# A change to a kernel

A Trainium2 kernel in raw Bass. Each change is traced through the code before it is run; then its result is given, and at the end why.

## The inputs

The reference program's inputs, by name, type and shape:

~~~text
x: float32 [6250, 128]
src: int32 [100000]
dst: int32 [100000]
edge_attr_128: float32 [100000, 128]
L0_gnn_W1: float32 [256, 128]
L0_gnn_b1: float32 [128]
L0_gnn_W2: float32 [128, 128]
L0_gnn_b2: float32 [128]
L0_gnn_W3: float32 [128, 128]
L0_gnn_b3: float32 [128]
L0_gnn_ln_w: float32 [128]
L0_gnn_ln_b: float32 [128]
L1_gnn_Wq: float32 [2, 128, 128]
L1_gnn_bq: float32 [2, 128]
L1_gnn_Wk: float32 [2, 128, 128]
L1_gnn_bk: float32 [2, 128]
L1_gnn_Wv: float32 [2, 128, 128]
L1_gnn_bv: float32 [2, 128]
L1_gnn_Wo: float32 [2, 128, 128]
L1_gnn_bo: float32 [2, 128]
L1_gnn_Wpos: float32 [2, 128, 128]
L1_gnn_bpos: float32 [2, 128]
L1_gnn_Wdeg: float32 [2, 1, 128]
L1_gnn_bdeg: float32 [2, 128]
L1_gnn_ln1_g: float32 [2, 128]
L1_gnn_ln1_b: float32 [2, 128]
L1_gnn_ln2_g: float32 [2, 128]
L1_gnn_ln2_b: float32 [2, 128]
L1_gnn_W1: float32 [2, 128, 512]
L1_gnn_b1: float32 [2, 512]
L1_gnn_W2: float32 [2, 512, 128]
L1_gnn_b2: float32 [2, 128]
~~~

## The kernel

This version passes the check below. Parts that the changes do not touch are left out, as marked.

~~~python
from contextlib import ExitStack
import concourse.bass as bass
from concourse import mybir
ALU = mybir.AluOpType
ACT = mybir.ActivationFunctionType
AX_X = mybir.AxisListType.X
F32 = mybir.dt.float32
BF16 = mybir.dt.bfloat16
I32 = mybir.dt.int32
ENGINE = mybir.EngineType
P = 128
N, E, D = 6250, 100000, 128
HEADS, HD, LAYERS, FF = 8, 16, 2, 512
# ... lines 14 to 17 left out
NT = -(-N // P)
# ... lines 19 to 22 left out
RSQRT_SEED = float(0x5F3759DF)
# ... lines 24 to 26 left out
QUAD, QUADS = 4, 16
# ... lines 28 to 32 left out
KV_SLOTS = 32
# ... lines 34 to 39 left out
ES_EDGES = P * ES_SUB
ES_TILES = -(-E // ES_EDGES)
# ... lines 42 to 44 left out
ES_STEPS = ES_ROUNDS * ES_SLOTS
# ... lines 46 to 54 left out
UNIT, BUFS = 4, 4
UNITS = -(-NT // UNIT)
# ... lines 57 to 59 left out
DUO = 2
DUOS = -(-NT // DUO)
FULL = DUOS - 1
assert NT == FULL * DUO + 1
# ... lines 64 to 68 left out
for _j in range(FULL - 1):
    assert (_j + 1) * AT_MOST <= FULL * ((_j + LAG) * SPAN + UPDATE_SLOT - 2) * QUAD
class Table:
    def __init__(self, no, name, edges, tiles, steps, src):
        self.no, self.name, self.edges, self.tiles = no, name, edges, tiles
        self.chunks = -(-tiles // P)
        self.step_chunks = -(-steps // P)
        self.rows, self.steps = self.chunks * P, self.step_chunks * P
# ... lines 77 to 80 left out
def gnn_kernel(nc, A, out):
    x, src, dst, edge_attr = A["x"], A["src"], A["dst"], A["edge_attr_128"]
    ES = Table(0, "es", ES_EDGES, ES_TILES, ES_STEPS, False)
    AT = Table(1, "at", AT_EDGES, AT_TILES, AT_STEPS, True)
    TABLES = (ES, AT)
    ctx = ExitStack()
    with ctx:
        ctx.enter_context(nc.allow_non_contiguous_dma(reason="columns of indices and of small parameters"))
# ... lines 89 to 98 left out
        for T in TABLES:
# ... lines 100 to 111 left out
        minus_past = sb("minus_past", [P, 2])
# ... lines 113 to 116 left out
        es_start = sb("es_start", [1, ES.steps], I32)
        es_nt = sb("es_nt", [1, ES.steps], I32)
        at_nt = sb("at_nt", [1, AT.steps], I32)
        unit_base = sb("unit_base", [1, DUOS], I32)
# ... lines 121 to 134 left out
        bank = ctx.enter_context(nc.psum_tensor("bank", [P, 8, 512], F32))
# ... lines 136 to 154 left out
        es_dst = area.take(ES.steps * ES_SUB).rearrange("p (s j) -> p s j", j=ES_SUB)
# ... lines 156 to 158 left out
        for T in TABLES:
            late = T is AT
            T.ends = area.take(2 * T.chunks).bitcast(I32).rearrange("p (c w) -> p c w", w=2)
            T.ones_steps = area.take(T.chunks).bitcast(BF16).rearrange("p (c w) -> p c w", w=2)
            T.incl = area.take(T.chunks)
            T.done = area.take(T.chunks * T.steps // 2).bitcast(BF16).rearrange("p (c s) -> p c s", c=T.chunks)
            T.tile_i = area.take(T.step_chunks).bitcast(I32)
            T.start = area.take(T.step_chunks)
            T.off = area.take(T.step_chunks, late)
            T.step_id = area.take(T.step_chunks, late)
            T.ftile = area.take(T.step_chunks, late)
            T.ftile_i = area.take(T.step_chunks, late).bitcast(I32)
            T.nt_i = area.take(T.step_chunks, late).bitcast(I32)
            T.nt_nodes = area.take(T.step_chunks, late)
            T.step_rows = area.take(T.step_chunks * T.width, late).bitcast(I32).rearrange("p (k w) -> p k w", w=T.width)
            T.rel = area.take(T.step_chunks * T.edges, late).rearrange("p (k e) -> p k e", e=T.edges)
        pairs = area.take(2 * AT.step_chunks, 1).bitcast(I32).rearrange("p (k w) -> p k w", w=2)
        pairs_in_order = area.take(2 * AT.step_chunks, 1).bitcast(I32).rearrange("p (k w) -> p k w", w=2)
        order_i = area.take(AT.step_chunks, 1).bitcast(I32)
        order_f = area.take(AT.step_chunks, 1)
        quarter = area.take(AT.step_chunks, 1)
        per_unit = [area.take(DUOS, 1) for _ in range(8)]
        grid = [area.take(max(FULL, AT.step_chunks) * FULL, 1) for _ in range(2)]
# ... lines 182 to 185 left out
        step_id_i = area.take(AT.step_chunks).bitcast(I32)
# ... lines 187 to 199 left out
        bias_rest = [raw_a[l][0:3, :] for l in range(LAYERS)]
        bias_part = [raw_qkv[l].bitcast(BF16)[0:3, 0:3 * D] for l in range(LAYERS)]
# ... lines 202 to 211 left out
        for b, t in enumerate((DUO, DUO, 1)):
# ... lines 213 to 250 left out
        s_incl = sem("steps_summed")
        s_done = sem("done_marked")
# ... lines 253 to 269 left out
        s_ahead = sem("steps_ahead_counted")
        s_order = sem("order_ready")
        s_again = sem("rows_gathered_in_order")
        s_wprep = sem("weights_mixed")
# ... lines 274 to 281 left out
        es_added = sem("es_added")
        hist_oh = sem("hist_onehots_ready")
        hist_mm = sem("hist_counted")
        s_degdve = sem("degree_parts_ready")
        s_degpow = sem("degree_std_ready")
        block = ctx.enter_context(nc.Block())
        def column(a):
# ... lines 289 to 295 stand in the diff
            tiled = dst[0:(T.tiles - 1) * e].rearrange("(t e) -> t e", e=e)[:, 0:e:e - 1]
            final = dst[(T.tiles - 1) * e:E].rearrange("(o e) -> o e", o=1)
            c = T.chunks - 1
            return [(T.ends[:, i, :], tiled[i * P:(i + 1) * P, :]) for i in range(c)] + [
                (T.ends[0:tail - 1, c, :], tiled[full:, :]),
                (T.ends[tail - 1:tail, c, :], final[:, 0:E - (T.tiles - 1) * e:E - (T.tiles - 1) * e - 1])]
        def rows_parts(T):
# ... lines 303 to 317 left out
        for T in TABLES:
# ... lines 319 to 327 left out
        def act_prepare(act):
            act.wait_ge(s_const, 1)
            for o, i in rows_parts(ES):
# ... lines 331 to 346 left out
        def pool_load_layers(pool, part):
            loads = []
            for l in range(LAYERS):
                w = {k[len("L1_gnn_"):]: v[l] for k, v in A.items() if k.startswith("L1_gnn_")}
                loads += [(raw_qkv[l][:, i * D:(i + 1) * D], w[k]) for i, k in enumerate(("Wq", "Wk", "Wv"))]
                loads += [(raw_pos[l], w["Wpos"]), (w_o[l][:, :], w["Wo"]), (w_up[l][:, :], w["W1"]),
                          (w_down[l][:, :, :], w["W2"].rearrange("(k p) n -> p k n", p=P))]
                loads += [(bqkv_row[l][:, i * D:(i + 1) * D], w[k].rearrange("(o d) -> o d", o=1))
                          for i, k in enumerate(("bq", "bk", "bv"))]
                cols = [w["ln1_g"], w["ln1_b"], w["bpos"], w["bdeg"], w["Wdeg"].rearrange("o d -> (o d)"), w["ln2_g"], w["ln2_b"]]
                loads += [(cols_l[l][:, i:i + 1], column(c)) for i, c in enumerate(cols)]
                loads += [(cols_l[l][:, 7:7 + FF // P], w["b1"].rearrange("(k p) -> p k", p=P)),
                          (rows_l[l][:, 0, :], w["bo"].partition_broadcast(P)),
                          (rows_l[l][:, 1, :], w["b2"].partition_broadcast(P))]
            n = -(-len(loads) // LOAD_PARTS)
            for o, i in loads[part * n:(part + 1) * n]:
                pool.dma_start(o, i).then_inc(s_wl, 16)
        def pool_prepare(pool):
# ... lines 365 to 374 left out
            pool.iota(step_id_i, [[P, AT.step_chunks]], base=0, channel_multiplier=1)
            pool.iota(node_id_i, [[P, NT]], base=0, channel_multiplier=1).then_inc(s_iota, 1)
            pool.wait_ge(s_const, 1)
            pool.affine_select(out=tri, in_=tri, pattern=[[1, P]], compare_op=ALU.is_ge, fill=0.0, base=0, channel_multiplier=-1)
            pool.affine_select(out=ident[:, :], in_=ident[:, :], pattern=[[1, P]], compare_op=ALU.is_equal, fill=0.0, base=0,
                               channel_multiplier=-1).then_inc(s_identity, 1)
        def pool_gather_rows(pool, T, chunks):
            pool.wait_ge(s_rows[T.name], n_rows[T.name])
            pool.wait_ge(s_tile_i, T.no + 1)
            for k in chunks:
# ... lines 385 to 389 left out
        def pool_gather_pairs(pool, chunks):
            pool.wait_ge(s_pairs_out, 16)
            pool.wait_ge(s_order, 1)
            for k in chunks:
                pool.indirect_dma_start(pairs_in_order[:, k, :], None, pairs_dram,
                                        bass.IndirectOffsetOnAxis(order_i[:, k:k + 1], 0)).then_inc(s_pairs_in, 16)
        def pool_gather_in_order(pool, chunks):
            pool.wait_ge(s_pairs_in, 16 * AT.step_chunks)
            for k in chunks:
# ... lines 399 to 401 left out
        def link(dve, ins):
            chain[0] += 1
            ins.then_inc(s_dve, 1)
            dve.wait_ge(s_dve, chain[0])
        def dve_prepare(dve):
# ... lines 407 to 413 left out
            dve.tensor_copy(iota_s, iota_i)
            dve.tensor_copy(iota_n[:, :], iota_i[:, 0:P])
            for T in TABLES:
                dve.tensor_copy(T.step_id, step_id_i[:, 0:T.step_chunks])
            dve.tensor_scalar(node_mask[:, :], node_id_i, float(N), None, ALU.is_lt)
            for i in range(2):
                dve.tensor_scalar(minus_past[:, i:i + 1], node_id_i[:, 0:1], float(i + 1), -1.0, ALU.is_ge, ALU.mult)
# ... lines 421 to 427 stand in the diff
            dve.wait_ge(s_issued, 1)
            dve.wait_ge(s_src, 16)
            dve.tensor_scalar(src_i[:, 1, :], src_i[:, 0, :], SHIFT, None, ALU.arith_shift_right)
            link(dve, dve.tensor_scalar(src_i[:, 0, :], src_i[:, 0, :], P - 1, None, ALU.bitwise_and))
            dve.tensor_copy(src_lo, src_i[:, 0, :])
            link(dve, dve.tensor_copy(src_hi, src_i[:, 1, :]))
            dve_node_tiles(dve, ES)
            dve_relative(dve, ES)
            dve.wait_ge(s_relt, 1)
            dve.tensor_copy(es_nt[:, :], row_of(TILE_BANK)).then_inc(s_es_nt, 1)
            dve.tensor_copy(es_dst.rearrange("p (k s) j -> p k s j", s=P),
                            bank[:, 6:8, :].rearrange("p b (j s) -> p b s j", s=P)).then_inc(s_tab, 1)
        START_BANK, TILE_BANK = 4, 5
        def row_of(b):
            return bank[0:1, b, 0:ES.steps]
        def dve_steps(dve, T):
            dve.wait_ge(s_ends[T.name], n_ends(T))
# ... lines 445 to 456 stand in the diff
            dve.tensor_copy(T.off, sums[:, :, 1])
            if T is ES:
                dve.tensor_scalar(T.start, sums[:, :, 0], float(T.edges), float(T.last_start), ALU.mult, ALU.min).then_inc(s_start, 1)
            dve.tensor_scalar(T.tile_i, sums[:, :, 0], float(T.rows - 1), None, ALU.min).then_inc(s_tile_i, 1)
        def dve_node_tiles(dve, T):
            dve.wait_ge(s_got[T.name], 16 * T.step_chunks)
            link(dve, dve.tensor_scalar(T.ftile_i, T.step_rows[:, :, T.width - 1], SHIFT, None, ALU.arith_shift_right))
            link(dve, dve.tensor_tensor(T.ftile, T.ftile_i, T.off, ALU.subtract))
            link(dve, dve.tensor_tensor(T.ftile, T.ftile, T.step_id, ALU.add))
            link(dve, dve.tensor_scalar(T.ftile, T.ftile, 0.0, float(NT - 1), ALU.max, ALU.min))
        def dve_relative(dve, T):
            if T is AT:
                dve.tensor_copy(T.nt_i, T.ftile)
            link(dve, dve.tensor_scalar(T.nt_nodes, T.ftile, float(P), None, ALU.mult))
            for k in range(T.step_chunks):
                rel = T.nt_nodes[:, k:k + 1]
                if T is ES:
                    last = dve.tensor_scalar(T.rel[:, k, :], T.step_rows[:, k, 0:T.edges], rel, None, ALU.subtract)
# ... lines 475 to 479 left out
        AHEAD_BANK = 2
        def dve_count_steps(dve):
            dve_node_tiles(dve, AT)
            dve.tensor_copy(pairs[:, :, 0], AT.tile_i)
            dve.tensor_copy(pairs[:, :, 1], AT.ftile).then_inc(s_pairs, 1)
            before = grid[0][:, 0:FULL * AT.step_chunks].rearrange("p (u k) -> p u k", u=FULL)
            link(dve, dve.tensor_scalar(quarter, AT.ftile, 1.0 / DUO, None, ALU.mult))
            link(dve, dve.tensor_tensor(before, quarter.unsqueeze(1).to_broadcast([P, FULL, AT.step_chunks]),
                                        iota_n[:, 1:DUOS].unsqueeze(2).to_broadcast([P, FULL, AT.step_chunks]), ALU.is_lt))
            dve.tensor_reduce(per_unit[0][:, 0:FULL], before, AX_X, ALU.add).then_inc(s_pairs, 1)
# ... lines 490 to 496 stand in the diff
                return a.unsqueeze(1).to_broadcast([P, n, FULL])
# ... lines 498 to 526 stand in the diff
            if what == 0:
                return bank[:, T.no, 0:T.chunks]
            return bank[:, T.no, 16:16 + 2 * T.step_chunks].rearrange("p (k w) -> p k w", w=2)
        QS = 1.0 / float(HD) ** 0.5
        W_BANK, REL_BANK, SRC_BANK, DEG_BANK = 1, 3, 1, 7
        SUM_AT = (0, 64)
        REL_CHUNKS = (range(0, 4), range(4, AT.step_chunks))
        def dve_weights(dve, n):
            if n == 0:
                dve.wait_ge(s_wl, 16 * WL_LOADS)
                for l in range(LAYERS):
                    c = cols_l[l]
                    dve.tensor_tensor(raw_pos[l], raw_pos[l], ident[:, :], ALU.add)
                    link(dve, dve.tensor_tensor(c[:, 2:3], c[:, 2:3], c[:, 3:4], ALU.add))
                    for i, k in enumerate((1, 2, 4)):
                        last = dve.tensor_copy(bc_l[l][:, i, :], c[:, k:k + 1].to_broadcast([P, P]))
                    last.then_inc(s_wprep, 1)
            if n == 1:
                for l in range(LAYERS):
                    b = bank[:, W_BANK + l, :]
                    dve.wait_ge(s_wmm, 1 + l)
                    dve.tensor_copy(pos_t[l], b[:, 0:P])
                    dve.tensor_scalar(wdeg_bc[l][:, 0:D], b[:, P:P + D], QS, None, ALU.mult)
                    dve.tensor_copy(wdeg_bc[l][:, D:3 * D], b[:, P + D:P + 3 * D]).then_inc(s_wprep, 1)
            if n == 2:
                for l in range(LAYERS):
                    a, c = bank[:, W_BANK + l, 0:3 * D], cols_l[l]
                    dve.wait_ge(s_wmm, 3 + l)
                    dve.tensor_copy(raw_a[l], a)
                    dve.tensor_scalar(w_qkv[l][:, 0:D], a[:, 0:D], c[:, 0:1], QS, ALU.mult, ALU.mult)
                    dve.tensor_scalar(w_qkv[l][:, D:3 * D], a[:, D:3 * D], c[:, 0:1], None, ALU.mult)
                    dve.tensor_tensor(b_up[l][:, :], bank[:, W_BANK + l, 3 * D:3 * D + FF // P], c[:, 7:11], ALU.add).then_inc(s_wprep, 1)
                    dve.tensor_scalar(w_up[l][:, :], w_up[l][:, :], c[:, 5:6], None, ALU.mult)
            if n == 3:
                for l in range(LAYERS):
                    b = bank[:, W_BANK + l, 0:3 * D]
# ... lines 563 to 578 stand in the diff
        def dve_attention_table(dve, n):
            rel, source = (bank[:, b:b + 2, :].rearrange("p b c -> p (b c)") for b in (REL_BANK, SRC_BANK))
            if n == 0:
                dve.wait_ge(s_again, 16 * AT.step_chunks)
                link(dve, dve.tensor_copy(AT.ftile, pairs_in_order[:, :, 1]))
                dve_relative(dve, AT)
            if n == 1:
                lo, hi = REL_CHUNKS[0].start * P, REL_CHUNKS[0].stop * P
                dve.wait_ge(s_relt, 2)
                dve.tensor_copy(at_negdst[:, lo:hi], rel[:, 0:hi - lo]).then_inc(s_tab, 1)
            if n == 2:
                lo, hi = REL_CHUNKS[1].start * P, REL_CHUNKS[1].stop * P
                dve.wait_ge(s_relt, 3)
                dve.tensor_copy(at_negdst[:, lo:hi], rel[:, 0:hi - lo]).then_inc(s_tab, 1)
                dve.wait_ge(s_relt, 4)
                dve.tensor_copy(at_src[:, :], source[:, 0:AT.steps]).then_inc(s_tab, 1)
# ... lines 595 to 603 left out
        def pe_steps(pe, T):
            pe.wait_ge(s_steps, T.no + 1)
            last = pe.matmul(small(T, 0), tri, T.ones_steps[:, :, 1], start=True, stop=T.chunks == 1, skip_group_check=True)
            for c in range(T.chunks - 1):
                last = pe.matmul(small(T, 0)[:, c + 1:], ones_b, T.ones_steps[:, c:c + 1, 1].to_broadcast([P, T.chunks - 1 - c]),
                                 start=False, stop=c == T.chunks - 2, skip_group_check=True)
            last.then_inc(s_incl, 1)
        def pe_tiles(pe, T):
            pe.wait_ge(s_done, T.no + 1)
            for k in range(T.step_chunks):
                for c in range(T.chunks):
                    last = pe.matmul(small(T, 1)[:, k, :], T.done[:, c, k * P:(k + 1) * P], T.ones_steps[:, c, :],
                                     start=c == 0, stop=c == T.chunks - 1)
            last.then_inc(s_tile, 1)
        def pe_prepare(pe):
            def columns_to_row(b, columns):
                for k in range(ES.step_chunks):
                    last = pe.transpose(bank[0:1, b, k * P:(k + 1) * P], columns[:, k:k + 1], ident[:, :])
                return last
            pe.wait_ge(s_identity, 1)
            pe_steps(pe, ES)
            pe_tiles(pe, ES)
            pe.wait_ge(s_start, 1)
            columns_to_row(START_BANK, ES.start).then_inc(s_start_row, 1)
            pe.wait_ge(s_rel, 1)
            columns_to_row(TILE_BANK, ES.ftile)
            for k in range(ES.step_chunks):
                for j in range(ES_SUB):
                    last = pe.transpose(bank[:, 6 + k, j * P:(j + 1) * P],
                                        ES.rel[:, k, :].rearrange("s (p j) -> s p j", j=ES_SUB)[:, :, j], ident[:, :])
            last.then_inc(s_relt, 1)
        def pe_weights(pe, n):
            for l in range(LAYERS):
                b = bank[:, W_BANK + l, :]
                pe.wait_ge(s_wprep, 1 + 2 * n + l)
                if n == 0:
                    pe.transpose(b[:, 0:P], raw_pos[l], ident[:, :])
                    last = pe.matmul(b[:, P:P + 3 * D], bc_l[l][:, 2, :], raw_qkv[l], start=True, stop=True)
                if n == 1:
                    pe.matmul(b[:, 0:3 * D], pos_t[l], raw_qkv[l], start=True, stop=True)
                    for k in range(FF // P):
                        last = pe.matmul(b[:, 3 * D + k:3 * D + k + 1], w_up[l][:, k * P:(k + 1) * P], cols_l[l][:, 6:7], start=True, stop=True)
                if n == 2:
                    pe.matmul(b[:, 0:3 * D], bc_l[l][:, 1, :], raw_qkv[l], start=True, stop=False)
                    pe.matmul(b[:, 0:3 * D], ones_f[0:1, :], bqkv_row[l], start=False, stop=False)
                    last = pe.matmul(b[:, 0:3 * D], bc_l[l][:, 0, :], raw_a[l], start=False, stop=True)
                last.then_inc(s_wmm, 1)
        def pe_attention_table(pe, n):
            def rows(b, source, chunks):
                for i, k in enumerate(chunks):
                    last = pe.transpose(bank[:, b + i // 4, i % 4 * P:(i % 4 + 1) * P], source[:, k, :], ident[:, :])
                last.then_inc(s_relt, 1)
            if n == 0:
                pe.wait_ge(s_rel, 2)
                rows(REL_BANK, AT.rel, REL_CHUNKS[0])
            if n == 1:
                pe.wait_ge(s_tab, 2)
                rows(REL_BANK, AT.rel, REL_CHUNKS[1])
                pe.wait_ge(s_wprep, 3 * LAYERS + 1)
                rows(SRC_BANK, src_f, range(AT.step_chunks))
# ... lines 664 to 672 left out
        def sp_edge_sums(sp):
            sp.wait_ge(s_start_in, 1)
            def body(i, first, last):
# ... lines 676 to 678 left out
                for n in range(ES_SLOTS if last else 2 * ES_SLOTS):
                    if not first:
                        sp.wait_ge(es_summed, (i - 1) * 2 * ES_SLOTS + n + 1)
                    sp.dma_start(es_attr[:, n // ES_SLOTS, n % ES_SLOTS, :, :],
                                 edge_attr[bass.ds(starts[n], ES_EDGES), :].rearrange("(p j) d -> p j d", j=ES_SUB)
                                 ).then_inc(es_in[n], 16)
            body(0, True, False)
# ... lines 686 to 692 stand in the diff
            for n, (lo, hi) in enumerate(zip(stops, stops[1:])):
                if n:
                    between(lo)
                with eng.Fori(lo, hi) as i:
                    body(i, False, False)
            body(ES_BODIES - 1, False, True)
        def act_edge_sums(act):
# ... lines 700 to 712 left out
            def body(i, first, last):
# ... lines 714 to 722 left out
        def pool_edge_sums(pool):
            pool.wait_ge(s_tab, 1)
            def body(i):
                for m in range(i * 2, min(i * 2 + 2, ES_ROUNDS - 1)):
                    h = m % 2
                    for s in range(POOL_SLOTS):
                        if m >= 2:
                            pool.wait_ge(es_summed, (m - 2) * ES_SLOTS + s + 1)
                        for j in range(ES_SUB):
                            one = pool.tensor_scalar(es_sel[:, h, s, j, :], iota_n[:, :], es_dst[:, m * ES_SLOTS + s, j:j + 1], None, ALU.is_equal)
                        one.then_inc(es_sel_pool, 1)
# ... lines 734 to 758 stand in the diff
                body(i)
        def pe_edge_sums(pe):
            def body(i, first, last_body):
                for h in range(2):
                    m = i * 2 + h
                    for s in range(0 if last_body and h == 1 else ES_SLOTS):
                        pe.wait_ge(es_in[h * ES_SLOTS + s], 16 * (i + 1))
# ... lines 766 to 773 left out
                        if not (first and h == 0):
# ... lines 775 to 777 left out
                                             start=j == 0, stop=j == ES_SUB - 1)
                        last.then_inc(es_summed, 1)
                    pe.wait_ge(hist_oh, m + 1)
                    for c in range(HIST_ROUND):
                        last = pe.matmul(bank[:, 0, 0:NT], oh_lo[h][:, :, c], oh_hi[h][:, c, :], start=first and h == 0 and c == 0,
                                         stop=last_body and h == 1 and c == HIST_ROUND - 1, skip_group_check=True)
                    last.then_inc(hist_mm, 1)
# ... lines 785 to 798 stand in the diff
            def codes_of(codes, m):
                return codes[:, bass.ds(m * HIST_ROUND, HIST_ROUND)]
            def low_one_hots(m, h):
                return dve.tensor_tensor(oh_lo[h], hist_iota[0:HIST_ROWS, :, :],
                                         codes_of(src_lo, m).unsqueeze(1).to_broadcast([HIST_ROWS, P, HIST_ROUND]), ALU.is_equal)
            def high_one_hots(m, h):
                return dve.tensor_tensor(oh_hi[h], tile_iota[0:HIST_ROWS, 0:NT].unsqueeze(1).to_broadcast([HIST_ROWS, HIST_ROUND, NT]),
                                         codes_of(src_hi, m).unsqueeze(2).to_broadcast([HIST_ROWS, HIST_ROUND, NT]), ALU.is_equal)
            def select(m, h, s):
                if not (isinstance(m, int) and m < 2):
                    dve.wait_ge(es_summed, (m - 2) * ES_SLOTS + s + 1)
                dve.tensor_tensor(es_sel[:, h, s, :, :], iota_n[:, :].unsqueeze(1).to_broadcast([P, ES_SUB, P]),
                                  es_dst[:, bass.ds(m * ES_SLOTS + s, 1), :].rearrange("p s j -> p (s j)").unsqueeze(2)
                                  .to_broadcast([P, ES_SUB, P]), ALU.is_equal).then_inc(es_sel_dve, 1)
            def body(i, first, last):
# ... lines 814 to 816 left out
                def add(m, h, s):
                    dve.wait_ge(es_summed, m * ES_SLOTS + s + 1)
                    if not (first and h == 0 and s == 0):
# ... lines 820 to 822 left out
                for h in range(1 if last else 2):
                    m = i * 2 + h
                    if not (first and h == 0):
# ... lines 826 to 832 left out
                    for s in range(2, ES_SLOTS):
                        add(m, h, s)
            low_one_hots(0, 0)
            high_one_hots(0, 0).then_inc(hist_oh, 1)
            dve.wait_ge(s_es_nt, 1)
            dve.wait_ge(s_agg, 1)
            def between(i):
# ... lines 840 to 856 stand in the diff
            dve.tensor_tensor(deg_tmp[:, :], deg[:, :], node_mask[:, :], ALU.mult).then_inc(s_degdve, 1)
        def dve_degree_mean(dve):
            link(dve, dve.tensor_reduce(stat[:, 0:1], bank[:, DEG_BANK, SUM_AT[0]:SUM_AT[0] + NT], AX_X, ALU.add))
            link(dve, dve.tensor_scalar(stat[:, 1:2], stat[:, 0:1], 1.0 / N, None, ALU.mult))
            link(dve, dve.tensor_scalar(deg[:, :], deg[:, :], stat[:, 1:2], None, ALU.subtract))
            link(dve, dve.tensor_tensor(deg[:, :], deg[:, :], node_mask[:, :], ALU.mult))
            dve.tensor_tensor(deg_tmp[:, :], deg[:, :], deg[:, :], ALU.mult).then_inc(s_degdve, 1)
        def dve_degree_variance(dve):
            link(dve, dve.tensor_reduce(stat[:, 2:3], bank[:, DEG_BANK, SUM_AT[1]:SUM_AT[1] + NT], AX_X, ALU.add))
            dve.tensor_scalar(stat[:, 3:4], stat[:, 2:3], 1.0 / (N - 1), None, ALU.mult).then_inc(s_degdve, 1)
        def dve_degree(dve):
# ... lines 868 to 870 left out
            dve.tensor_scalar(deg[:, :], deg[:, :], stat[:, 6:7], None, ALU.mult).then_inc(s_wprep, 1)
# ... lines 872 to 878 left out
        def rstd_steps(k):
            return (f"rstd{k}", f"shift{k}")
        def each(name, n):
            return tuple(f"{name}{k}" for k in range(n))
# ... lines 883 to 895 left out
        class Unit:
# ... lines 897 to 902 left out
            def nodes(self, buf, lo=0, hi=D):
                return buf[:, bass.ds(self.base, self.t), lo:hi]
            def rows(self, d):
                if d.shape[0] == N and isinstance(self.base, int) and self.base == NT - 1:
                    return d[(NT - 1) * P:N, :].rearrange("(t p) c -> p t c", t=1), LAST_ROWS
                return d[bass.ds(self.base * P, self.t * P), :].rearrange("(t p) c -> p t c", p=P), P
# ... lines 909 to 929 left out
        def dense_done(eng):
            for b in range(BUFS):
                units = range(b, UNITS, BUFS)
                for who in ("pe", "act", "dve", "pool"):
                    eng.wait_ge(step_sem[who, b], sum(len(steps_of(who, unit_tiles(n))) for n in units))
                for name, n in TRANSFERS.items():
                    eng.wait_ge(move_sem[name, b], 16 * n * len(units))
# ... lines 937 to 965 left out
        def pool_dense(pool):
            def rstd(u, k):
                neg_mean, var_eps, factor, shift = stat_rows(u)
# ... lines 969 to 971 left out
                pool.tensor_tensor(shift, factor, neg_mean, ALU.mult).then_inc(unit_sem("pool", u), 1)
# ... lines 973 to 995 left out
        def pe_dense(pe):
# ... lines 997 to 1019 left out
            def mlp_step(a, c, d, e):
# ... lines 1021 to 1026 left out
                if e and isinstance(e.base, int) and e.base == 0:
                    pe.wait_ge(s_wprep, 6 + LAYERS)
# ... lines 1029 to 1044 left out
        def act_dense(act):
            def move(u, side, dest, func=ACT.Copy, **kw):
                act.activation(dest[:, 0:u.cols], bank[:, 2 * u.b + side, 0:u.cols], func, **kw).then_inc(unit_sem("act", u), 1)
            def normalise(u, k, rows, dest, func=ACT.Identity):
                _, _, factor, shift = stat_rows(u)
                act.wait_ge(*done("pool", f"shift{k}", u))
                for t in range(u.t):
                    last = act.activation(dest[u.b][:, t, :], rows[u.b][:, t, :], func, bias=shift[:, t:t + 1], scale=factor[:, t:t + 1])
# ... lines 1053 to 1087 left out
        def dve_dense(dve):
# ... lines 1089 to 1113 left out
            def loop_logits(u):
# ... lines 1115 to 1119 left out
                count(u, dve.tensor_reduce(raw, z[u.b][:, 0:u.t, :].rearrange("p t (h c) -> p (t h) c", h=HEADS), AX_X, ALU.add))
                dve.wait_ge(*done("dve", "logit", u))
                count(u, dve.tensor_tensor(number, raw, raw, ALU.is_equal))
# ... lines 1123 to 1153 left out
        def scale_steps(k):
            return (f"bn{k}", f"mean{k}", f"var{k}", f"seed{k}") + tuple(
                f"{what}{k}_{n}" for n in range(NEWTON) for what in ("square", "ratio", "root")) + (f"shift{k}",)
        def update_steps(who, t, part):
# ... lines 1158 to 1161 left out
            }[who][part]
# ... lines 1163 to 1169 left out
        UPDATE_UNITS, UPDATE_TILES, UPDATE_BANKS = (FULL - 1, 1, 1), (DUO, DUO, 1), ((6, 7), (0, 1), (2, 3))
        WHO, SETS, PARTS = ("pe", "act", "dve"), range(3), range(2)
        update_sem = {(who, part, b): sem(f"{who}_{('update', 'project')[part]}{b}") for who in WHO for part in PARTS for b in SETS}
        update_move = {(name, b): sem(f"update_{name}{b}") for name in UPDATE_TRANSFERS for b in SETS}
        class Updated:
# ... lines 1175 to 1186 left out
            def nodes(self, buf, lo=0, hi=D):
                return buf[:, bass.ds(self.base, self.t), lo:hi]
            def degree(self):
                return deg[:, bass.ds(self.base, self.t)]
            def rows(self, d):
                if self.t == 1:
                    return d[(NT - 1) * P:min(d.shape[0], NPAD), :].rearrange("(t p) c -> p t c", t=1)
                return d[0:FULL * DUO * P, :].rearrange("(t p) c -> p t c", p=P)[:, bass.ds(self.base, DUO), :]
# ... lines 1195 to 1201 left out
            def sem(self, who, part=0):
                return update_sem[who, part, self.b]
            def done(self, who, step):
                part = int(step not in update_steps(who, self.t, 0))
                steps = update_steps(who, self.t, part)
                return self.sem(who, part), len(steps) * self.j + steps.index(step) + 1 + update_count(who, part, self.b, self.l)
# ... lines 1208 to 1210 left out
        def update_count(who, part, b, layers):
            return len(update_steps(who, UPDATE_TILES[b], part)) * UPDATE_UNITS[b] * (min(layers, LAYERS - 1) if part else layers)
# ... lines 1213 to 1216 left out
        class Updates:
# ... lines 1218 to 1220 left out
            def load(self, j, n):
                if self.engine is None:
                    return [None] * n
                _, bases = nc.values_load_multi_w_load_instructions(
                    unit_base[0:1, bass.ds(j, n)], engines=(self.engine,), min_val=0,
                    max_val=NT - 1 - DUO, skip_runtime_bounds_check_because=CLAMPED)
# ... lines 1227 to 1240 left out
            def rest(self):
                bases = self.load(FULL - 2, 2)
                before = Updated(self.l, FULL - 2, bases[0])
# ... lines 1244 to 1251 left out
        assert 2 * AT_BODIES - LAG == FULL - 1
        def update_done(eng, l):
            for b in SETS:
                for who in WHO:
                    for part in PARTS:
                        if part == 0 or l + 1 < LAYERS:
                            eng.wait_ge(update_sem[who, part, b], update_count(who, part, b, l + 1))
# ... lines 1259 to 1279 left out
        def pe_update(pe, l):
            def transposes(u, rows, part):
                for t in range(u.t):
                    last = pe.transpose(u.bank(0)[:, t * P:(t + 1) * P], rows[:, t, :], ident[:, :])
                last.then_inc(u.sem("pe", part), 1)
# ... lines 1285 to 1334 left out
        def act_update(act, l):
            def move(u, side, dest, func=ACT.Copy, part=0, **kw):
                act.activation(dest, u.bank(side), func, **kw).then_inc(u.sem("act", part), 1)
            def normalise(u, k, rows, dest):
                _, factor, _, shift = u.stats(k)[1]
                act.wait_ge(*u.done("dve", f"shift{k}"))
                for t in range(u.t):
                    last = act.activation(dest[:, t, :], rows[:, t, :], ACT.Identity, bias=shift[:, t:t + 1], scale=factor[:, t:t + 1])
# ... lines 1343 to 1349 left out
            def stages(r, u):
# ... lines 1351 to 1369 left out
                if u.more:
                    if r == SLOT["z1"]:
                        normalise(u, 1, u["y"], u["zn"])
                    if r == SLOT["xt_sb"]:
                        act.wait_ge(*u.done("pe", "xt"))
                        move(u, 0, u["tn"], part=1)
# ... lines 1376 to 1379 left out
        def dve_update(dve, l):
            def count(u, ins, part=1):
                ins.then_inc(u.sem("dve", part), 1)
# ... lines 1383 to 1386 left out
            def stats(u, k, rows):
                mean_var, (var_eps, root, part, shift), halves = u.stats(k)
# ... lines 1389 to 1401 left out
                for n in range(NEWTON):
                    count(u, dve.scalar_tensor_tensor(out=part, in0=root, scalar=-0.5, in1=root, op0=ALU.mult, op1=ALU.mult), k)
                    dve.wait_ge(*u.done("dve", f"square{k}_{n}"))
                    count(u, dve.tensor_tensor(part, part, var_eps, ALU.mult), k)
                    dve.wait_ge(*u.done("dve", f"ratio{k}_{n}"))
                    count(u, dve.scalar_tensor_tensor(out=root, in0=part, scalar=1.5, in1=root, op0=ALU.add, op1=ALU.mult), k)
                    dve.wait_ge(*u.done("dve", f"root{k}_{n}"))
                count(u, dve.scalar_tensor_tensor(out=shift, in0=mean_var[:, :, 0], scalar=-1.0, in1=root, op0=ALU.mult, op1=ALU.mult), k)
# ... lines 1410 to 1414 left out
            def loop_logits(u):
# ... lines 1416 to 1420 left out
                count(u, dve.tensor_reduce(raw, u["zn"].rearrange("p t (h c) -> p (t h) c", h=HEADS), AX_X, ALU.add))
                dve.wait_ge(*u.done("dve", "logit"))
                count(u, dve.tensor_tensor(number, raw, raw, ALU.is_equal))
# ... lines 1424 to 1484 left out
        def pool_attention(pool, l):
            k0 = l * AT_QUADS
            def body(i, first, last):
                for r in range(QUADS):
                    slot = r % (KV_QUADS)
                    k = i * QUADS + r
                    if not (first and r < KV_QUADS):
                        pool.wait_ge(Z.msg, k0 + k - KV_QUADS + 1)
                    half = r * QUAD // KV_SLOTS
                    if slot == 0:
                        pool.wait_ge(Z.idx, (k0 // QUADS + i) * HALVES + half + 1)
                    pool.sem_inc(Z.turn, 1)
                    for j in range(QUAD):
                        n = slot * QUAD + j
                        pool.indirect_dma_start(kv[:, n, :], None, kv_dram[l], bass.IndirectOffsetOnAxis(idx_stage[:, half % 2, n:n + 1], 0)
                                                ).then_inc(Z.kv_in[slot], 16)
            run_bodies(pool, body)
        def sp_attention(sp, l):
            update = Updates(sp, l, sp_update(sp, l))
            def body(i, first, last):
# ... lines 1505 to 1508 left out
        def act_attention(act, l):
            k0 = l * AT_QUADS
            update = Updates(act, l, act_update(act, l))
            def select(k, r, step, first):
                if not first:
# ... lines 1514 to 1527 left out
            def body(i, first, last):
                for r in range(QUADS):
# ... lines 1530 to 1535 left out
                    if not (first and r < 2):
# ... lines 1537 to 1547 left out
        def pe_attention(pe, l):
# ... lines 1549 to 1577 left out
            def body(i, first, last):
                for r in range(QUADS):
# ... lines 1580 to 1586 left out
                    if not (first and r == 0):
# ... lines 1588 to 1597 left out
        def dve_attention(dve, l):
# ... lines 1599 to 1619 left out
            def stage_indices(i, half):
                dve.tensor_copy(idx_stage[:, half % 2, :], at_src[:, bass.ds(i * BODY + half * KV_SLOTS, KV_SLOTS)]).then_inc(Z.idx, 1)
            def stage_first():
                for half in range(2):
                    stage_indices(0, half)
            def body(i, first, last):
                for r in range(QUADS):
# ... lines 1627 to 1635 left out
                    behind = 0 if first and r < GROUP else 2
                    if r % GROUP == 0:
                        tiles = load_tiles((k - behind) * QUAD, (GROUP - 2 + behind) * QUAD)
                    def join(j):
                        if not (first and r < 2):
# ... lines 1641 to 1643 left out
                    dve.tensor_reduce(a[:, 0, :], prod[:, r % 2, :, :].rearrange("p j (h c) -> p (j h) c", h=HEADS), AX_X,
                                      ALU.add).then_inc(Z.att, 1)
                    if not (first and r == 0):
# ... lines 1647 to 1649 left out
                    dve.tensor_tensor(a[:, 1, :], a[:, 0, :], a[:, 0, :], ALU.is_equal).then_inc(Z.att, 1)
# ... lines 1651 to 1667 left out
        def _(dve):
# ... lines 1669 to 1673 left out
            dve.wait_ge(s_order, 2)
# ... lines 1675 to 1679 left out
        def _(sp):
# ... lines 1681 to 1686 left out
            sp.wait_ge(s_order, 2)
# ... lines 1688 to 1704 left out
        def _(pool):
            pool_prepare(pool)
            pool_gather_rows(pool, ES, range(ES.step_chunks))
# ... lines 1708 to 1720 left out
        def _(pe):
# ... lines 1722 to 1727 left out
            pe.wait_ge(s_order, 2)
# ... lines 1729 to 1749 left out
~~~

## The check

Each version is built for the chip and then run in the instruction-level simulator with its race detector on. The run must end, and the outputs must be finite and agree with the reference within bounds. A version can fail by a data race, a semaphore race, a deadlock, NaN or inf, wrong values, a read of memory that it has not written, or a refusal by the build. The simulator fills memory that was never written with NaN and refuses most reads of bytes that still belong to an earlier tile.

## Change 1, to the kernel above

~~~diff
--- before.py
+++ after.py
@@ -289,7 +289,7 @@
             return a.rearrange("(p o) -> p o", o=1)
         n_rows = {"es": 0, "at": 0}
         W0_LOADS = 3 + 2 + 3
-        LOAD_PARTS = 5
+        LOAD_PARTS = 10
         WL_LOADS = LAYERS * (3 + 1 + 1 + 1 + 1 + 3 + 7 + 1 + 2)
         def ends_parts(T):
             e, full, tail = T.edges, (T.chunks - 1) * P, T.tiles - (T.chunks - 1) * P
@@ -421,7 +421,7 @@
             dve.tensor_copy(tile_iota, iota_i[:, 0:P])
             link(dve, dve.tensor_copy(hist_iota, iota_i[:, 0:P].unsqueeze(2).to_broadcast([P, P, HIST_ROUND])))
             dve_steps(dve, ES)
-            dve_done(dve, ES)
+            dve_done(dve, ES, 0, ES.chunks)
             dve_tiles(dve, ES)
             dve.wait_ge(s_start_row, 1)
             dve.tensor_copy(es_start[:, :], row_of(START_BANK)).then_inc(s_start_in, 1)
@@ -445,12 +445,14 @@
             link(dve, dve.tensor_scalar(T.ends, T.ends, SHIFT, None, ALU.arith_shift_right))
             dve.scalar_tensor_tensor(out=T.ones_steps[:, :, 1], in0=T.ends[:, :, 1], scalar=1.0, in1=T.ends[:, :, 0], op0=ALU.add,
                                      op1=ALU.subtract).then_inc(s_steps, 1)
-        def dve_done(dve, T):
-            dve.wait_ge(s_incl, T.no + 1)
-            link(dve, dve.tensor_copy(T.incl, small(T, 0)))
-            for c in range(T.chunks):
+        def dve_done(dve, T, lo, hi):
+            if lo == 0:
+                dve.wait_ge(s_incl, T.no + 1)
+                link(dve, dve.tensor_copy(T.incl, small(T, 0)))
+            for c in range(lo, hi):
                 last = dve.tensor_scalar(T.done[:, c, :], iota_s[:, 0:T.steps], T.incl[:, c:c + 1], None, ALU.is_ge)
-            last.then_inc(s_done, 1)
+            if hi == T.chunks:
+                last.then_inc(s_done, 1)
         def dve_tiles(dve, T):
             dve.wait_ge(s_tile, T.no + 1)
             sums = small(T, 1)
@@ -490,7 +492,7 @@
         def pe_count_steps(pe):
             pe.wait_ge(s_pairs, 2)
             pe.matmul(bank[:, AHEAD_BANK, 0:FULL], ones_f[:, :], per_unit[0][:, 0:FULL], start=True, stop=True).then_inc(s_ahead, 1)
-        def dve_order_steps(dve):
+        def dve_order_steps(dve, half):
             first, count, key, rank, start, end, shift = (t[:, 0:FULL] for t in per_unit[1:])
             units = iota_n[:, 0:FULL]
             def rows(a, n=FULL):
@@ -498,29 +500,31 @@
             def columns(a):
                 return a.unsqueeze(2).to_broadcast([P, a.shape[1], FULL])
             less, part = (g[:, 0:FULL * FULL].rearrange("p (u v) -> p u v", u=FULL) for g in grid)
-            dve.wait_ge(s_ahead, 1)
-            dve.memset(first[:, 0:1], 0.0)
-            link(dve, dve.tensor_copy(first[:, 1:FULL], bank[:, AHEAD_BANK, 0:FULL - 1]))
-            link(dve, dve.tensor_tensor(count, bank[:, AHEAD_BANK, 0:FULL], first, ALU.subtract))
-            link(dve, dve.scalar_tensor_tensor(out=key, in0=count, scalar=float(DUOS), in1=units, op0=ALU.mult, op1=ALU.add))
-            link(dve, dve.tensor_tensor(less, rows(key), columns(key), ALU.is_lt))
-            dve.tensor_reduce(rank, less, AX_X, ALU.add)
-            link(dve, dve.tensor_tensor(part, less, rows(count), ALU.mult))
-            link(dve, dve.tensor_reduce(start, part, AX_X, ALU.add))
-            dve.tensor_tensor(end, start, count, ALU.add)
-            link(dve, dve.tensor_tensor(shift, first, start, ALU.subtract))
-            inside, below = (g[:, 0:AT.step_chunks * FULL].rearrange("p (k u) -> p k u", u=FULL) for g in grid)
-            n = AT.step_chunks
-            dve.tensor_tensor(inside, columns(AT.step_id), rows(start, n), ALU.is_ge)
-            link(dve, dve.tensor_tensor(below, columns(AT.step_id), rows(end, n), ALU.is_lt))
-            link(dve, dve.tensor_tensor(inside, inside, below, ALU.mult))
-            link(dve, dve.tensor_tensor(inside, inside, rows(shift, n), ALU.mult))
-            link(dve, dve.tensor_reduce(order_f, inside, AX_X, ALU.add))
-            dve.tensor_tensor(order_i, order_f, AT.step_id, ALU.add).then_inc(s_order, 1)
-            link(dve, dve.tensor_tensor(less, rows(rank), columns(units), ALU.is_equal))
-            link(dve, dve.tensor_tensor(part, less, rows(units), ALU.mult))
-            link(dve, dve.tensor_reduce(key, part, AX_X, ALU.add))
-            dve.tensor_scalar(unit_base[0:1, 0:FULL], key[0:1, :], float(DUO), None, ALU.mult).then_inc(s_order, 1)
+            if half == 0:
+                dve.wait_ge(s_ahead, 1)
+                dve.memset(first[:, 0:1], 0.0)
+                link(dve, dve.tensor_copy(first[:, 1:FULL], bank[:, AHEAD_BANK, 0:FULL - 1]))
+                link(dve, dve.tensor_tensor(count, bank[:, AHEAD_BANK, 0:FULL], first, ALU.subtract))
+                link(dve, dve.scalar_tensor_tensor(out=key, in0=count, scalar=float(DUOS), in1=units, op0=ALU.mult, op1=ALU.add))
+                link(dve, dve.tensor_tensor(less, rows(key), columns(key), ALU.is_lt))
+                dve.tensor_reduce(rank, less, AX_X, ALU.add)
+                link(dve, dve.tensor_tensor(part, less, rows(count), ALU.mult))
+                link(dve, dve.tensor_reduce(start, part, AX_X, ALU.add))
+                dve.tensor_tensor(end, start, count, ALU.add)
+                link(dve, dve.tensor_tensor(shift, first, start, ALU.subtract))
+            if half == 1:
+                inside, below = (g[:, 0:AT.step_chunks * FULL].rearrange("p (k u) -> p k u", u=FULL) for g in grid)
+                n = AT.step_chunks
+                dve.tensor_tensor(inside, columns(AT.step_id), rows(start, n), ALU.is_ge)
+                link(dve, dve.tensor_tensor(below, columns(AT.step_id), rows(end, n), ALU.is_lt))
+                link(dve, dve.tensor_tensor(inside, inside, below, ALU.mult))
+                link(dve, dve.tensor_tensor(inside, inside, rows(shift, n), ALU.mult))
+                link(dve, dve.tensor_reduce(order_f, inside, AX_X, ALU.add))
+                dve.tensor_tensor(order_i, order_f, AT.step_id, ALU.add).then_inc(s_order, 1)
+                link(dve, dve.tensor_tensor(less, rows(rank), columns(units), ALU.is_equal))
+                link(dve, dve.tensor_tensor(part, less, rows(units), ALU.mult))
+                link(dve, dve.tensor_reduce(key, part, AX_X, ALU.add))
+                dve.tensor_scalar(unit_base[0:1, 0:FULL], key[0:1, :], float(DUO), None, ALU.mult).then_inc(s_order, 1)
         def n_ends(T):
             return 16 * (T.chunks + 1)
         def small(T, what):
@@ -563,16 +567,17 @@
                     dve.wait_ge(s_wmm, 5 + l)
                     dve.tensor_scalar(bias_rest[l][:, 0:D], b[0:3, 0:D], QS, None, ALU.mult)
                     link(dve, dve.tensor_copy(bias_rest[l][:, D:3 * D], b[0:3, D:3 * D]))
-                for i in range(2):
-                    for l in range(LAYERS):
-                        last = dve.tensor_copy(bias_part[l], bias_rest[l])
-                        if i == l == 0:
-                            last.then_inc(s_wprep, 1)
-                    link(dve, last)
-                    for l in range(LAYERS):
-                        last = dve.scalar_tensor_tensor(out=bias_rest[l], in0=bias_part[l], scalar=minus_past[0:3, i:i + 1], in1=bias_rest[l],
-                                                        op0=ALU.mult, op1=ALU.add)
-                    link(dve, last)
+            if n in (3, 4):
+                for l in range(LAYERS):
+                    last = dve.tensor_copy(bias_part[l], bias_rest[l])
+                    if n == 3 and l == 0:
+                        last.then_inc(s_wprep, 1)
+                link(dve, last)
+                for l in range(LAYERS):
+                    last = dve.scalar_tensor_tensor(out=bias_rest[l], in0=bias_part[l], scalar=minus_past[0:3, n - 3:n - 2], in1=bias_rest[l],
+                                                    op0=ALU.mult, op1=ALU.add)
+                link(dve, last)
+            if n == 4:
                 for l in range(LAYERS):
                     last = dve.tensor_copy(bias_rows[l][:, :], bias_rest[l])
                 last.then_inc(s_wprep, 1)
@@ -686,7 +691,7 @@
             with sp.Fori(1, ES_BODIES - 1) as i:
                 body(i, False, False)
             body(ES_BODIES - 1, False, True)
-        STOPS = tuple(range(2, 26))
+        STOPS = tuple(range(2, 29))
         def run_rounds(eng, body, between=None):
             body(0, True, False)
             stops = (1,) + (STOPS if between else ()) + (ES_BODIES - 1,)
@@ -734,25 +739,23 @@
             def between(i):
                 if i == 2:
                     pool_load_first(pool)
-                if i == 4:
-                    pool_load_layers(pool, 0)
-                if i == 6:
-                    pool_load_layers(pool, 1)
-                if i == 7:
+                if i in range(3, 8):
+                    pool_load_layers(pool, i - 3)
+                if i == 8:
                     pool_gather_rows(pool, AT, range(0, 4))
-                if i == 8:
+                if i == 9:
                     pool_gather_rows(pool, AT, range(4, AT.step_chunks))
-                if i in (9, 10, 11):
-                    pool_load_layers(pool, i - 7)
+                if i in range(10, 15):
+                    pool_load_layers(pool, i - 5)
                 if i == 12:
                     pool_write_pairs(pool)
-                if i == 14:
+                if i == 15:
                     pool_gather_pairs(pool, range(0, 4))
-                if i == 15:
+                if i == 16:
                     pool_gather_pairs(pool, range(4, AT.step_chunks))
-                if i == 17:
+                if i == 18:
                     pool_gather_in_order(pool, range(0, 4))
-                if i == 18:
+                if i == 19:
                     pool_gather_in_order(pool, range(4, AT.step_chunks))
             for i in range(ES_BODIES):
                 between(i)
@@ -785,14 +788,14 @@
             def between(i):
                 if i == 3:
                     pe_steps(pe, AT)
-                if i == 5:
+                if i == 6:
                     pe_tiles(pe, AT)
-                if i == 11:
+                if i == 12:
                     pe_count_steps(pe)
-                if i in (15, 17, 19):
-                    pe_weights(pe, (i - 15) // 2)
-                if i in (22, 24):
-                    pe_attention_table(pe, (i - 22) // 2)
+                if i in (17, 19, 21):
+                    pe_weights(pe, (i - 17) // 2)
+                if i in (25, 27):
+                    pe_attention_table(pe, (i - 25) // 2)
             run_rounds(pe, body, between)
         def dve_edge_sums(dve):
             dve.wait_ge(s_tab, 1)
@@ -840,17 +843,21 @@
                 if i == 2:
                     dve_steps(dve, AT)
                 if i == 4:
-                    dve_done(dve, AT)
-                if i == 6:
+                    dve_done(dve, AT, 0, 4)
+                if i == 5:
+                    dve_done(dve, AT, 4, AT.chunks)
+                if i == 7:
                     dve_tiles(dve, AT)
-                if i == 10:
+                if i == 11:
                     dve_count_steps(dve)
-                if i == 12:
-                    dve_order_steps(dve)
-                if i in (14, 16, 18, 20):
-                    dve_weights(dve, (i - 14) // 2)
-                if i in (21, 23, 25):
-                    dve_attention_table(dve, (i - 21) // 2)
+                if i in (13, 14):
+                    dve_order_steps(dve, i - 13)
+                if i in (16, 18, 20, 22):
+                    dve_weights(dve, (i - 16) // 2)
+                if i == 23:
+                    dve_weights(dve, 4)
+                if i in (24, 26, 28):
+                    dve_attention_table(dve, (i - 24) // 2)
             run_rounds(dve, body, between)
             dve.wait_ge(hist_mm, ES_ROUNDS)
             link(dve, dve.tensor_scalar(deg[:, :], bank[:, 0, 0:NT], 1.0, None, ALU.add))
~~~

### Trace

1. Hunks in order.
- `LOAD_PARTS` 5 to 10: slice size in `pool_load_layers`, semaphore `s_wl`.
- `dve_prepare`: call becomes `dve_done(dve, ES, 0, ES.chunks)`.
- `dve_done` takes `lo, hi`: `T.incl`, `T.done`, `s_incl`, `s_done`.
- `dve_order_steps` takes `half`: `grid`, `per_unit`, `order_i`, `unit_base`, `s_ahead`, `s_order`.
- `dve_weights`: the two trips over i become n = 3 and n = 4; `bias_part`, `bias_rest`, `bias_rows`, `s_wprep`.
- `STOPS` 2..25 becomes 2..28.
- Pool, PE and DVE `between` tables are renumbered.

2. Do the loads still cover the list? Per layer: 3 + 1 + 1 + 1 + 1 + 3 + 7 + 1 + 2 = 20, so 40 loads. n = ceil(40/10) = 4; parts 0..9 give 0:4 up to 36:40. `if i in range(3, 8)` gives parts 0..4 and `if i in range(10, 15)` with `i - 5` gives 5..9. Each part occurs once, so `s_wl` ends at 640, and `dve.wait_ge(s_wl, 16 * WL_LOADS)` asks for 640. That is the full count, so no partial-count hazard arises.

3. Do some loads move earlier onto live bytes? Loads 0..3 move from 4 to 3, 8..11 from 6 to 5, 16..19 from 9 to 7. The allocations of `raw_qkv`, `raw_pos`, `cols_l` are left out. Nothing printed aliases them to something live in rounds 3 to 7; the visible alias, `bias_part` in `raw_qkv`, is written at n = 3 after `s_wmm` 5 + l. No fault is shown.

4. Is `STOPS` still below `ES_BODIES - 1`? The reshape of banks 6:8 with s = 128 fixes `ES_SUB` at 4, hence 512 edges per tile and 196 tiles, two step chunks (256 rows). Steps needed are about 196 + 48 = 244; `range(2, ES_SLOTS)` and an odd round count suit 4 slots: 61 rounds, 31 bodies. The exact constants are left out. Stops run 1, 2, ..., 28, 30: the first loop is body 1, a middle one is 14 to 15, the last is 28 to 30. The ranges are nonempty, and then `body(30, False, True)` runs. No between index exceeds 28, so none is skipped.

5. `dve_done` for ES: lo = 0 waits `s_incl` 1, copies, writes both chunks, hi = chunks increments `s_done` to 1. For AT: `AT_EDGES` is left out, but the transposes of `AT.rel[:, k, :]` into all partitions imply 128, so 782 tiles and 7 chunks. At 4, chunks 0..3 run after the linked copy of `T.incl`; at 5, chunks 4..6, `last` is bound, `s_done` becomes 2. The increment on chunk 6 covers 0..3? VectorE is strict FIFO, and several bodies of work with completion waits lie between; the old code also signalled seven writes by the last. `pe_tiles` at 6 waits `s_done` 2. Covered.

6. Does bank 1 collide? `small(AT, 0)` is read at DVE 4 and linked; PE writes `small(AT, 1)` in the same bank only after `s_done` 2. `dve_tiles` at 7 waits `s_tile` 2. `W_BANK` is 1 too, first written at PE 17 behind `s_wprep`, which DVE raises at 16, after reading the sums at 7. The Trainium skill makes simultaneous access to one bank and quadrant by two engines an error; these waits separate them.

7. `dve_order_steps` halves. Half 0 ends with `link(dve, ... shift ...)`; `end` was issued before it on the FIFO. Half 1 then writes `inside` over `less` and `below` over `part`: their readers, the `rank` and `start` reductions and the product of `less` and `count` into `part`, precede that link. `start`, `end`, `shift`, `rank` are in `per_unit`, and the printed parts of the DVE body between write `oh_lo`, `oh_hi`, `es_sel`, not these. `inside`, `below`, `n` are defined and used in the same branch; `units`, `rows`, `columns` are above both. `s_order` reaches 1 and 2 as before.

8. Bias split. At n = 3 `b` is read, then i = 0: copies of both layers, `s_wprep` to 7 on l = 0, link, updates with `minus_past[0:3, 0:1]`, link. At n = 4: copies, link, updates with `[0:3, 1:2]`, link, then `bias_rows` and `s_wprep` to 8. The same order of arithmetic results. Could the increment to 7 let PE overwrite bank 1 or 2 too early? `pe.wait_ge(s_wprep, 3 * LAYERS + 1)` is 7, and that copy follows the linked reads of both banks. n = 4 touches no PSUM. The dense wait `6 + LAYERS` = 8 is met only by n = 4.

9. Deadlock by rounds. Producers against consumers: DVE 2, PE 3, DVE 4 and 5, PE 6, DVE 7, Pool 8 and 9, DVE 11, PE 12 and Pool 12, DVE 13 and 14, Pool 15 and 16, Pool 18 and 19, DVE 24. Weights: DVE 16, PE 17, DVE 18, PE 19, DVE 20, PE 21, DVE 22 and 23. Table: DVE 24, PE 25, DVE 26, PE 27, DVE 28.
Does any consumer wait at an index not later than its producer's? Only none in strict chains: `pool_write_pairs` at 12 needs DVE 11. DVE reaches between 11 after body 10, which needs Pool body 10 at most, issued before Pool between 12. DVE 28 needs PE between 27, after PE body 26, whose selections DVE has issued. No cycle appears.

10. Index maps: `(i - 17) // 2` gives 0, 1, 2; `(i - 25) // 2` gives 0, 1; `(i - 16) // 2` gives 0..3; `(i - 24) // 2` gives 0, 1, 2. `i - 13` gives halves 0, 1. All calls exist once. `pool_write_pairs` shares 12 with load part 7; both are queued, and the DVE wait for 640 lies at 16, after Pool 14.

11. `link` uses `chain[0]` in `between`, outside the `Fori` bodies, so the splits keep absolute values right. No new operand shape or memory occurs: `minus_past` column slices are [3, 1] as before.

12. Weighing: no fault is found. The riskiest new access is half 1 reusing `grid` and reading `shift` a body later, closed by `link(dve, dve.tensor_tensor(shift, first, start, ALU.subtract))`. The residual doubt is the unseen storage of weights loaded earlier and the unseen `ES_BODIES`. The forecast is a pass.

Verdict before the run: it passes the check (chance of passing: 90 in 100).

### Result

The version passed the check.

## Why change 1 passed

A near version deadlocked:

~~~text
DeadlockException: Deadlock detected!
simulate(): machine quiescent with 6 timeline(s) still parked — deadlock:
  The program has branches, so an instruction said to be still to come may never run.
  Core 0: PL is stuck at I-24570 (RegisterMove, just before kernel.py:394): order_ready (Sem134) is 0 and must be >= 1. Nothing found on this core adds to it.
  Core 0: DVE is stuck at I-1721 (EventSemaphore, just before kernel.py:825): es_summed (Sem151) is 120 and must be >= 121. PE I-29465 (Matmult, kernel.py:780) would add 1, but comes 4 instructions after I-29461, where PE is stuck; 115 more instructions would add to it.
[cut]
~~~

From that version to this one:

~~~diff
--- before.py
+++ after.py
@@ -493,5 +493,5 @@
             pe.wait_ge(s_pairs, 2)
             pe.matmul(bank[:, AHEAD_BANK, 0:FULL], ones_f[:, :], per_unit[0][:, 0:FULL], start=True, stop=True).then_inc(s_ahead, 1)
-        def dve_order_steps(dve, part):
+        def dve_order_steps(dve, half):
             first, count, key, rank, start, end, shift = (t[:, 0:FULL] for t in per_unit[1:])
             units = iota_n[:, 0:FULL]
@@ -501,5 +501,5 @@
                 return a.unsqueeze(2).to_broadcast([P, a.shape[1], FULL])
             less, part = (g[:, 0:FULL * FULL].rearrange("p (u v) -> p u v", u=FULL) for g in grid)
-            if part == 0:
+            if half == 0:
                 dve.wait_ge(s_ahead, 1)
                 dve.memset(first[:, 0:1], 0.0)
@@ -513,5 +513,5 @@
                 dve.tensor_tensor(end, start, count, ALU.add)
                 link(dve, dve.tensor_tensor(shift, first, start, ALU.subtract))
-            if part == 1:
+            if half == 1:
                 inside, below = (g[:, 0:AT.step_chunks * FULL].rearrange("p (k u) -> p k u", u=FULL) for g in grid)
                 n = AT.step_chunks
~~~

The easiest place to break is the guard in `dve_order_steps`. Before either test runs, the function executes `less, part = (g[:, 0:FULL * FULL]...)`. The parameter is `half`, a name the function never assigns, so `if half == 0:` and `if half == 1:` still test the integer passed by `dve_order_steps(dve, i - 13)`. Half 0 is emitted at 13 and half 1 at 14, and `s_order` gets both of its increments.

The near version named the parameter `part`. The unpacking rebound it to a view of `grid`; `part == 0` and `part == 1` then compared that view with an integer, no longer the argument. Both increments of `s_order` stand behind `part == 1`, and the message finds none, so that test was false and half 1 was not emitted; the same holds for half 0 by the same comparison. The message fits: `order_ready` "is 0 and must be >= 1. Nothing found on this core adds to it." Pool parks at `pool.wait_ge(s_order, 1)` in `pool_gather_pairs`. DVE's wait for `es_summed` 121 (30 rounds of 4 done) is likely a consequence: PE, which would add to it, is parked too, likely starved by Pool.

The deciding rule is Python name binding, read from the code. The message shows only the missing increment, not the rebinding. The kernel before the change had no such parameter and emitted everything unconditionally. A chip run is not run.

The trace in hindsight. The forecast was right. Step 7 came nearest: it checked the names used in both branches ("`units`, `rows`, `columns` are above both") and counted `s_order`, but never asked whether `half` is rebound before its tests. Step 12 therefore put the greatest risk on reuse of `grid`, not on the guard.

Step 5 is false in "several bodies of work with completion waits lie between": from `between(4)` to `between(5)` the loop is `Fori(4, 5)`, one body.

Step 4's 61 rounds and 31 bodies, step 5's `AT_EDGES`, step 3's storage of weights, and parts of the DVE body in steps 7 and 9 rest on left-out lines or inference. The pass settles these doubts for the simulator's run only.

To carry over. When a function is split by a new parameter that guards its branches, check that no assignment in the function, tuple unpacking included, rebinds that name before the tests, and that each semaphore increment behind the guards is still emitted.
